# A change to a kernel

A Trainium2 kernel in Tile for eight cores. Each change is traced through the code before it is run; then its result is given, and at the end why.

## The inputs

From the reference program:

~~~python
kernel_name = 'mk_seq_postln_d1_jaxref_r4_859797'
~~~

The reference program's inputs, by name, type and shape, before any split over the cores:

~~~text
L0_attn_x: bfloat16 [2, 1024, 512]
L0_attn_Wq: bfloat16 [512, 512]
L0_attn_bq: bfloat16 [512]
L0_attn_Wk: bfloat16 [128, 512]
L0_attn_bk: bfloat16 [128]
L0_attn_Wv: bfloat16 [128, 512]
L0_attn_bv: bfloat16 [128]
L0_attn_Wo: bfloat16 [512, 512]
L0_attn_bo: bfloat16 [512]
L0_ffn_gate_w: bfloat16 [1408, 512]
L0_ffn_up_w: bfloat16 [1408, 512]
L0_ffn_down_w: bfloat16 [512, 1408]
L0_ffn_gate_s: bfloat16 [1408]
L0_ffn_up_s: bfloat16 [1408]
L0_ffn_down_s: bfloat16 [512]
~~~

## The kernel

This version passes the check below. Parts that the changes do not touch are left out, as marked.

~~~python
from collections import deque
import numpy as np
import concourse.bass as bass
import concourse.tile as tile
from concourse import mybir
from concourse.libnrt import PhysicalAddress, get_dma_mask_from_physical, logical_to_physical_core_id
F32 = mybir.dt.float32
BF = mybir.dt.bfloat16
FH = mybir.dt.float16
U32 = mybir.dt.uint32
I32 = mybir.dt.int32
AF = mybir.ActivationFunctionType
OP = mybir.AluOpType
AX = mybir.AxisListType
P = 128
D = 512
INTER = 1408
NI = INTER // P
SEQ = 1024
QW = 0.4
def input_shard_spec():
    return {"L0_attn_x": ("core_a", None, None)}
def _tables():
    inv = 1.0 / 10000.0 ** (np.arange(0, 16, 2, dtype=np.float32) / np.float32(16))
    ang = np.arange(SEQ, dtype=np.float32)[:, None] * inv[None, :].astype(np.float32)
    c = np.concatenate([np.cos(ang), np.cos(ang)], -1)
    s = np.concatenate([-np.sin(ang), np.sin(ang)], -1)
    cs = np.stack([c, s], 1).astype(np.float32)
    return np.ascontiguousarray(cs.reshape(8, P, 32).transpose(1, 0, 2))
def kernel(tc, ins, outs):
# ... lines 31 to 36 left out
    with ExitStack() as es, nc.allow_low_precision(reason="bf16 and fp16 operands"), nc.allow_non_contiguous_dma(reason="broadcast rows"):
        con = es.enter_context(tc.sbuf_pool(name="con", bufs=1))
        wk = es.enter_context(tc.sbuf_pool(name="wk", bufs=2))
        pp = es.enter_context(tc.sbuf_pool(name="pp", bufs=8))
        ps_s = es.enter_context(tc.psum_pool(name="ps_s", bufs=1))
        ps_o = es.enter_context(tc.psum_pool(name="ps_o", bufs=2))
        ps_m = es.enter_context(tc.psum_pool(name="ps_m", bufs=2))
        wkT = con.tile([P, 4, 128], BF, name="wkT")
        wkn = con.tile([P, D], BF, name="wkn")
        wvn = con.tile([P, D], BF, name="wvn")
        wvT = con.tile([P, 4, 128], BF, name="wvT")
        wqT = [con.tile([P, 4, 256], BF, name=f"wqT{h}") for h in range(2)]
        woT = con.tile([P, 4, D], BF, name="woT")
        gT = con.tile([P, 4, INTER], BF, name="gT")
        uT = con.tile([P, 4, INTER], BF, name="uT")
        dT = con.tile([P, NI, D], BF, name="dT")
        xT0 = [con.tile([P, 4, 256], BF, name=f"xT0{j}") for j in range(2)]
        xT1 = con.tile([P, 4, 512], BF, name="xT1")
        xoT = [con.tile([P, 4, P], BF, name=f"xoT{t}") for t in range(2)]
        xown = [con.tile([P, D], BF, name=f"xown{t}") for t in range(2)]
        xob = [con.tile([P, D], BF, name=f"xob{t}") for t in range(2)]
        csq = con.tile([P, 2, 2, 16], F32, name="csq")
        cs = con.tile([P, 8, 2, 16], F32, name="cs")
        idh = con.tile([P, P], FH, name="idh")
        idb = con.tile([P, P], BF, name="idb")
        brow = con.tile([P, 768], BF, name="brow")
        bo_b = con.tile([P, D], BF, name="bo_b")
        zero = con.tile([P, P], BF, name="zero")
        ones = con.tile([P, P], BF, name="ones")
        warm = con.tile([P, 512], BF, name="warm")
        gs_b = con.tile([P, INTER], BF, name="gs_b")
        us_b = con.tile([P, INTER], BF, name="us_b")
        qB = con.tile([P, 256], F32, name="qB")
        ds_b = con.tile([P, D], BF, name="ds_b")
        dsh = con.tile([P, D], BF, name="dsh")
        Kn = [con.tile([P, 4, 2, 4, 32], FH, name=f"Kn{u}") for u in range(2)]
        Vn = [con.tile([P, 4, 8, 32], BF, name=f"Vn{u}") for u in range(2)]
        Qn = [con.tile([P, 2, 4, 4, 32], FH, name=f"Qn{t}") for t in range(2)]
        Qt = [con.tile([P, 2, 4, 32], FH, name=f"Qt{t}") for t in range(2)]
        KT = [con.tile([P, 2, 256], FH, name=f"KT{u}") for u in range(4)]
        QT = [[con.tile([P, 4, P], FH, name=f"QT{t}{g}") for g in range(2)] for t in range(2)]
        SUM = con.tile([P, 2, 2, 16], F32, name="SUM")
        onat = [con.tile([P, D], BF, name=f"onat{t}") for t in range(2)]
        n2 = [con.tile([P, 32], F32, name=f"n2_{t}") for t in range(2)]
        top = [con.tile([P, 1], F32, name=f"top_{t}") for t in range(2)]
        oh = [con.tile([P, 32], F32, name=f"oh_{t}") for t in range(2)]
        noh = [con.tile([P, 32], F32, name=f"noh_{t}") for t in range(2)]
        otop = [con.tile([P, D], BF, name=f"otop{t}") for t in range(2)]
        gath = [con.tile([P, 7, D], BF, name=f"gath{t}") for t in range(2)]
        x1c = [con.tile([P, D], BF, name=f"x1c{t}") for t in range(2)]
        z20 = con.tile([P, D], F32, name="z20")
        oT1 = con.tile([P, 4, P], BF, name="oT1")
        eps = con.tile([P, 1], F32, name="eps")
        mhalf = con.tile([P, 1], F32, name="mhalf")
        okb = con.tile([P, 2, 32], BF, name="okb")
        flag = con.tile([1, 1], I32, name="flag")
        res = [con.tile([P, D], BF, name=f"res{t}") for t in range(2)]
# ... lines 94 to 130 left out
        junk = wk.tile([P, 1], BF, name="junk")
        nc.scalar.activation(junk[:], warm[:, 0:1], AF.Exp)
        now = [-900.0]
        dve_end = [900.0]
        class Dve:
            def __getattr__(self, name):
                op = getattr(nc.vector, name)
                def call(*a, **k):
                    src = a[1] if len(a) > 1 and hasattr(a[1], "dtype") else a[0]
                    n = 1
                    for d in src.shape[1:]:
                        n *= d
                    fast = name == "tensor_copy" and src.dtype not in (F32, U32, I32)
                    dve_end[0] = max(dve_end[0], now[0] + 400) + n * (0.52 if fast else 1.05) + (200 if n <= 64 else 110)
                    return op(*a, **k)
                return call
        dve = Dve()
        def after_dve(more=0):
            return dve_end[0] + 250 + more
        cols = [0]
        def mm(out, lhsT, rhs, start, stop, **kw):
            n = 1
            for d in rhs.shape[1:]:
                n *= d
            cols[0] += n
            nc.tensor.matmul(out, lhsT=lhsT, rhs=rhs, start=start, stop=stop, **kw)
        def tr(out, in_, ident):
            cols[0] += P
            nc.tensor.transpose(out, in_, ident)
        def kv_mm(u, ps, h, tiles=(0, 1, 2, 3)):
            w = wkT if h == 0 else wvT
            for n, i in enumerate(tiles):
                xs = xT1[:, :, i * P : (i + 1) * P] if u else xT0[i // 2][:, :, (i % 2) * P : (i % 2 + 1) * P]
                for kt in range(4):
                    mm(ps[:, n, :], xs[:, kt, :], w[:, kt, :], kt == 0, False)
                mm(ps[:, n, :], ones[:], brow[:, 512 + h * 128 : 640 + h * 128], False, True)
        def v_copy(u, ps, eng):
            eng(Vn[u][:, :, :, 0:16], ps[:].rearrange("p t (h d) -> p t h d", d=16))
        def k_rope(u, ps, i0=0, n=4, between=None):
            kin = ps.rearrange("p t (h d) -> p t h d", d=16)
            ct = cs[:, 4 * u + i0 : 4 * u + i0 + n]
            t1 = wk.tile([P, 4, 8, 16], FH, name="t1")[:, 0:n]
            t2 = wk.tile([P, 4, 8, 16], FH, name="t2")[:, 0:n]
            dve.tensor_tensor(t2[:, :, :, 0:8], kin[:, :, :, 8:16], ct[:, :, 1, 0:8].unsqueeze(2).to_broadcast([P, n, 8, 8]), OP.mult)
            dve.tensor_tensor(t2[:, :, :, 8:16], kin[:, :, :, 0:8], ct[:, :, 1, 8:16].unsqueeze(2).to_broadcast([P, n, 8, 8]), OP.mult)
            dve.tensor_tensor(t1, kin, ct[:, :, 0].unsqueeze(2).to_broadcast([P, n, 8, 16]), OP.mult)
            if between:
                between()
            kout = Kn[u][:, i0 : i0 + n].rearrange("p t g j d -> p t (g j) d")[:, :, :, 0:16]
            dve.tensor_tensor(kout, t1, t2, OP.add)
        def k_tr(u, i0, pt):
            for i in range(2):
                for gg in range(2):
                    tr(pt[:, gg, i, :], Kn[u][:, i0 + i, gg].rearrange("p j d -> p (j d)"), idh[:])
        def k_copy(u, pt, eng):
            eng(KT[u][:].rearrange("p g (t k) -> p g t k", k=P), pt)
        def x_tr(t, pt):
            for kt in range(4):
                tr(pt[:, kt, :], xown[t][:, kt * P : (kt + 1) * P], idb[:])
            dve.tensor_copy(xoT[t][:], pt)
        def q_mm(t, gg, ps):
            for kt in range(4):
                mm(ps, xoT[t][:, kt, :], wqT[gg][:, kt, :], (kt == 0), False)
            mm(ps, ones[:], brow[:, gg * 256 : (gg + 1) * 256], False, True)
        def q_rope(t, gg, src):
            qin = src.rearrange("p (h d) -> p h d", d=16)
            t1 = wk.tile([P, 16, 16], FH, name="tq1")
            t2 = wk.tile([P, 16, 16], FH, name="tq2")
            dve.tensor_tensor(t2[:, :, 0:8], qin[:, :, 8:16], csq[:, t, 1, 0:8].unsqueeze(1).to_broadcast([P, 16, 8]), OP.mult)
            dve.tensor_tensor(t2[:, :, 8:16], qin[:, :, 0:8], csq[:, t, 1, 8:16].unsqueeze(1).to_broadcast([P, 16, 8]), OP.mult)
            dve.tensor_tensor(t1[:], qin, csq[:, t, 0].unsqueeze(1).to_broadcast([P, 16, 16]), OP.mult)
            a = t1[:].rearrange("p (j r) d -> p j r d", r=4)
            b = t2[:].rearrange("p (j r) d -> p j r d", r=4)
            o = Qn[t][:, gg].rearrange("p r j d -> p j r d")[:, :, :, 0:16]
            dve.tensor_tensor(o, a, b, OP.add)
        def qheads(t):
            return Qn[t][:].rearrange("p g r j d -> p (g r j) d")
        def q_norm(t, sq):
            dve.tensor_reduce(n2[t][:], sq[:], AX.X, OP.add)
            dve.tensor_reduce(top[t][:], n2[t][:], AX.X, OP.max)
        def q_shift(t):
            dve.tensor_reduce(top[t][:], n2[t][:], AX.X, OP.max)
            ohm = wk.tile([P, 32], F32, name="ohm")
            dve.tensor_scalar(ohm[:], n2[t][:], top[t][:], -30000.0, OP.is_ge, OP.mult)
            dve.scalar_tensor_tensor(qheads(t)[:, :, 16:17], n2[t][:].unsqueeze(2), -QW, ohm[:].unsqueeze(2), OP.mult, OP.add)
        def q_tr(t, gg, pt):
            for r in range(4):
                tr(pt[:, r, :], Qn[t][:, gg, r].rearrange("p j d -> p (j d)"), idh[:])
        def q_copy(t, gg, pt, eng):
            eng(QT[t][gg][:], pt)
        steps = [(0, 0, c) for c in range(4)] + [(0, 1, c) for c in range(8)] + [(0, 0, c) for c in range(4, 8)]
        steps += [(1, gg, c) for gg in range(2) for c in range(8)]
        def unit(m):
            return steps[m][0] * 2 + steps[m][1]
        def scores(m, h):
            t, gg, c = steps[m]
            s = ps_s.tile([P, 2, 512], F32, tag="sa" if h == 0 else "sb", name="pss")
            for i in range(2):
                j = 2 * h + i
                nc.tensor.matmul(
                    s[:, i, :],
                    lhsT=KT[c // 2][32 * j : 32 * j + 32, gg, (c % 2) * P : (c % 2 + 1) * P],
                    rhs=QT[t][gg][32 * j : 32 * j + 32].rearrange("p r q -> p (r q)"),
                    start=True, stop=True,
                )
            now[0] += 904
            e = pp.tile([P, 2, 512], BF, tag="e", name="e")
            nc.scalar.activation(e[:], s[:], AF.Exp, scale=0.25)
            return e
        qtt = con.tile([P, 2, 2, P], FH, name="qtt")
        mxt = con.tile([P, 2, 2], F32, name="mxt")
        qdone, locked = [0], [False]
        otile = {}
        obs = {}
        ready = [False, False]
        def get_o(m):
            if unit(m) not in otile:
                otile[unit(m)] = ps_o.tile([P, 512], F32, tag="o", name="pso")
            return otile[unit(m)]
        def pv(m, ea, eb):
            t, gg, c = steps[m]
            o = get_o(m)
            for j in range(4):
                e = ea if j < 2 else eb
                nc.tensor.matmul(
                    o[32 * j : 32 * j + 32, :],
                    lhsT=Vn[c // 4][:, c % 4, gg * 4 + j, :],
                    rhs=e[:, j % 2, :],
                    start=(c == 0), stop=(c == 7), tile_position=(0, 32 * j), skip_group_check=True,
                )
        def gen_kvq():
            pt = ps_m.tile([P, 4, P], BF, tag="m", name="psx1")
            x_tr(1, pt[:])
            yield 0
            pk1 = ps_m.tile([P, 4, 128], F32, tag="m", name="psk1")
# ... lines 266 to 268 left out
            k_rope(1, pk1[:])
            kdone = after_dve()
            yield 0
            ps = ps_m.tile([P, D], F32, tag="m", name="psq")
            q_mm(1, 0, ps[:, 0:256])
            yield 0
            q_mm(1, 1, ps[:, 256:512])
            q_rope(1, 0, ps[:, 0:256])
            yield min(kdone, 10500)
            pt = ps_m.tile([P, 2, 2, 2, P], FH, tag="m", name="pskt1")
            for i in range(2):
                k_tr(1, 2 * i, pt[:, i])
            for i in range(2):
                k_copy(2 + i, pt[:, i], dve.tensor_copy)
            kdone = after_dve()
            q_rope(1, 1, ps[:, 256:512])
            top_head(0)
            yield min(kdone, 14000)
            pv1 = ps_m.tile([P, 4, 128], F32, tag="m", name="psv1")
            kv_mm(1, pv1[:, 0:2], 1, (0, 1))
            yield 0
            kv_mm(1, pv1[:, 2:4], 1, (2, 3))
            v_copy(1, pv1, dve.tensor_copy)
            yield 0
        def gen_k0b():
            kv_mm(0, pv0[:, 2:4], 1, (2, 3))
            v_copy(0, pv0, dve.tensor_copy)
            yield 0
            ptb = ps_m.tile([P, 2, 2, P], FH, tag="m", name="pskt0b")
            k_tr(0, 2, ptb)
            k_copy(1, ptb[:], dve.tensor_copy)
            q_rope(0, 1, qB[:])
            qdone[0] = after_dve()
            yield 0
        def gen_q0b():
            yield min(qdone[0], 5000)
            pt = ps_m.tile([P, 4, P], FH, tag="m", name="psqt")
            q_tr(0, 1, pt)
            q_copy(0, 1, pt[:], dve.tensor_copy)
            yield 0
        def top_head(t):
            dve.tensor_scalar(oh[t][:], n2[t][:], top[t][:], None, OP.is_ge)
            q = qheads(t)[:, :, 0:16]
            qm = wk.tile([P, 2, 4, 4, 16], FH, name="qm")
            dve.tensor_tensor(qm[:].rearrange("p g r j d -> p (g r j) d"), q, oh[t][:].unsqueeze(2).to_broadcast([P, 32, 16]), OP.mult)
            for gg in range(2):
                dve.tensor_reduce(Qt[t][:, gg, :, 0:16], qm[:, gg].rearrange("p r j d -> p j d r"), AX.X, OP.add)
        def top_scores(t, h):
            ps = ps_m.tile([P, 512], F32, tag="m", name=f"pstops{h}")
            for i in range(2):
                for gg in range(2):
                    mm(ps[:, i * 256 : (i + 1) * 256], qtt[:, t, gg, :], KT[2 * h + i][:, gg, :], (gg == 0), (gg == 1))
            dve.tensor_reduce(mxt[:, t, h : h + 1], ps[:], AX.X, OP.max)
            return ps
        def gen_tops():
            q = qheads(1)[:, :, 0:16]
            sq = wk.tile([P, 32, 16], BF, name="sq1")
            dve.tensor_tensor(sq[:], q, q, OP.mult)
            q_norm(1, sq)
            top_head(1)
            yield after_dve()
            pt = ps_m.tile([P, 2, 2, P], FH, tag="m", name="pstop")
            for t in (1, 0):
                for gg in range(2):
                    tr(pt[:, t, gg, :], Qt[t][:, gg].rearrange("p j d -> p (j d)"), idh[:])
            dve.tensor_copy(qtt[:], pt[:])
            yield after_dve()
            for h in range(2):
                top_scores(1, h)
                yield 0
            mt = wk.tile([P, 1], F32, name="mt")
            dve.tensor_tensor(mt[:], mxt[:, 1, 0:1], mxt[:, 1, 1:2], OP.max)
            free = after_dve()
            a = wk.tile([P, 32], F32, name="sa")
            dve.tensor_scalar(a[:], n2[1][:], QW, None, OP.mult)
            b = wk.tile([P, 32], F32, name="sb")
            dve.scalar_tensor_tensor(b[:], a[:], mt[:], oh[1][:], OP.subtract, OP.mult)
            dve.tensor_tensor(qheads(1)[:, :, 16:17], b[:].unsqueeze(2), a[:].unsqueeze(2), OP.subtract)
            done = after_dve()
            yield free
            locked[0] = True
            tops = [top_scores(0, 0)]
            yield done
            pt = ps_o.tile([P, 2, 4, P], FH, tag="o", name="psqt")
            for gg in range(2):
                q_tr(1, gg, pt[:, gg])
            for gg in range(2):
                q_copy(1, gg, pt[:, gg], dve.tensor_copy)
            yield 0
            tops.append(top_scores(0, 1))
            yield 0
            ready[1] = True
            t = 0
            dve.tensor_scalar(noh[t][:], n2[t][:], top[t][:], None, OP.is_lt)
            nm = wk.tile([P, 1], F32, name="nm")
            dve.tensor_scalar(nm[:], mxt[:, t, 0:1], mxt[:, t, 1:2], -0.25, OP.max, OP.mult)
            yield 0
            et = wk.tile([P, 2, 512], BF, name="et")
            for h in range(2):
                nc.scalar.activation(et[:, h, :], tops[h][:], AF.Exp, bias=nm[:], scale=0.25)
            locked[0] = False
            extra[0] = 1800
            yield max(after_dve(), now[0]) + 2000
            pt = ps_m.tile([P, 8, P], BF, tag="m", name="pset")
            for c in range(8):
                tr(pt[:, c, :], et[:, c // 4, (c % 4) * P : (c % 4 + 1) * P], idb[:])
            eT = wk.tile([P, 8, P], BF, name="eT")
            dve.tensor_copy(eT[:], pt[:])
            yield after_dve()
            po = ps_m.tile([P, 8, 17], F32, tag="m", name="psot")
            for c in range(8):
                mm(po[:], eT[:, c, :], Vn[c // 4][:, c % 4, :, 0:17], (c == 0), (c == 7))
                if c == 3:
                    yield 0
            rt = wk.tile([P, 8], F32, name="rt")
            dve.reciprocal(rt[:], po[:, :, 16])
            ot = wk.tile([P, 8, 16], BF, name="ot")
            dve.tensor_tensor(ot[:], po[:, :, 0:16], rt[:].unsqueeze(2).to_broadcast([P, 8, 16]), OP.mult)
            for gg in range(2):
                a = ot[:, gg * 4 : gg * 4 + 4].unsqueeze(2).to_broadcast([P, 4, 4, 16])
                w = oh[t][:, gg * 16 : gg * 16 + 16].rearrange("p (r j) -> p j r", r=4).unsqueeze(3).to_broadcast([P, 4, 4, 16])
                dve.tensor_tensor(otop[t][:, gg * 256 : (gg + 1) * 256].rearrange("p (j r d) -> p j r d", r=4, d=16), a, w, OP.mult)
            ready[0] = True
            yield 0
        def gen_fin(t, gg, apart):
            ob = obs[t * 2 + gg]
            yield after_dve()
            while apart and not ready[0]:
                yield None
            pt = ps_m.tile([P, 4, 4, 32], BF, tag="m", name="psob")
            for r in range(4):
                tr(pt[:, r].rearrange("p j d -> p (j d)"), ob[:, r * P : (r + 1) * P], idb[:])
            dve.tensor_copy(SUM[:, t, gg, :].rearrange("p (r j) -> p r j", r=4), pt[:, :, :, 16])
            rec = wk.tile([P, 16], F32, name="rec")
            dve.tensor_scalar(rec[:], SUM[:, t, gg, :], 1e-35, None, OP.max)
            dve.reciprocal(rec[:], rec[:])
            if apart:
                dve.tensor_tensor(rec[:], rec[:], noh[t][:, gg * 16 : gg * 16 + 16], OP.mult)
            ov_ = onat[t][:, gg * 256 : (gg + 1) * 256]
            dve.tensor_tensor(
                ov_.rearrange("p (j r d) -> p r j d", r=4, d=16), pt[:, :, :, 0:16],
                rec[:].rearrange("p (r j) -> p r j", r=4).unsqueeze(3).to_broadcast([P, 4, 4, 16]), OP.mult)
            if apart:
                dve.tensor_tensor(ov_, ov_, otop[t][:, gg * 256 : (gg + 1) * 256], OP.add)
            yield after_dve()
        def rsqrt_dve(var):
            v = wk.tile([P, 1], F32, name="rs_v")
            dve.tensor_scalar(v[:], var, 1e-5, None, OP.add)
            b = wk.tile([P, 1], U32, name="rs_b")
            dve.tensor_scalar(b[:], v[:].bitcast(U32), 1, None, OP.logical_shift_right)
            y = wk.tile([P, 1], F32, name="rs_y")
            dve.tensor_scalar(y[:].bitcast(I32), b[:].bitcast(I32), -1.0, float(0x5F3759DF), OP.mult, OP.add)
            for _ in range(2):
                a = wk.tile([P, 1], F32, name="rs_a")
                dve.tensor_scalar(a[:], y[:], y[:], v[:], OP.mult, OP.mult)
                dve.tensor_scalar(a[:], a[:], -0.5, 1.5, OP.mult, OP.add)
                y2 = wk.tile([P, 1], F32, name="rs_y")
                dve.tensor_scalar(y2[:], y[:], a[:], None, OP.mult)
                y = y2
            return y
        def ln_stats(zs, how="pool"):
            st = wk.tile([P, len(zs), 6], F32, name=f"st{len(zs)}")
            for i, z in enumerate(zs):
                dve.bn_stats(st[:, i, :], z)
            mv = wk.tile([P, 2], F32, name="mv")
            dve.bn_aggr(mv[:], st[:])
            if how == "dve":
                return mv, rsqrt_dve(mv[:, 1:2])
            if how == "act":
                nm = wk.tile([P, 1], F32, name="nm1")
                dve.tensor_scalar(nm[:], mv[:, 0:1], -1.0, None, OP.mult)
                lv = wk.tile([P, 1], F32, name="rs_l")
                nc.scalar.activation(lv[:], mv[:, 1:2], AF.Ln, bias=eps[:])
                y = wk.tile([P, 1], F32, name="rs_y")
                nc.scalar.activation(y[:], lv[:], AF.Exp, scale=-0.5)
                return mv, y, nm
            y = wk.tile([P, 1], F32, name="rs_y")
            v = wk.tile([P, 1], F32, name="rs_v")
            nc.gpsimd.tensor_scalar(v[:], mv[:, 1:2], 1e-5, None, OP.add)
            nc.gpsimd.tensor_tensor(y[:], v[:], mhalf[:], OP.pow)
            return mv, y
        def ln_apply(dst, z, mv, y):
            dve.tensor_scalar(dst, z, mv[:, 0:1], y[:], OP.subtract, OP.mult)
        def lnorm(dst, z, how="pool"):
            ln_apply(dst, z, *ln_stats([z], how))
        def trans4(dst, src):
            pt = ps_m.tile([P, 4, P], BF, tag="m", name="pst4")
            for kt in range(4):
                tr(pt[:, kt, :], src[:, kt * P : (kt + 1) * P], idb[:])
            dve.tensor_copy(dst, pt[:])
        def gen_ln1(t):
            oT = wk.tile([P, 4, P], BF, name="oT")
            trans4(oT[:], onat[t])
            yield after_dve()
            ps = ps_m.tile([P, D], F32, tag="m", name="psy")
            for kt in range(4):
                mm(ps[:], oT[:, kt, :], woT[:, kt, :], (kt == 0), (kt == 3))
                if kt == 1:
                    yield 0
            z = wk.tile([P, D], F32, name="z")
            dve.tensor_tensor(z[:], ps[:], xob[t][:], OP.add)
            lnorm(x1c[t][:], z[:], "dve")
            yield after_dve()
        def silu_gate(pg, n):
            th = wk.tile([P, 4, P], F32, name="th")
            nc.scalar.activation(th[:, 0:n], pg[:, 0:n], AF.Tanh, scale=0.5)
            sg = wk.tile([P, 4, P], F32, name="sg", bufs=3)
            dve.scalar_tensor_tensor(sg[:, 0:n], th[:, 0:n], 1.0, pg[:, 0:n], OP.add, OP.mult)
            return sg
        def gen_ffn(t, z2):
            x1T = wk.tile([P, 4, P], BF, name="x1T")
            trans4(x1T[:], x1c[t])
            yield after_dve()
            hT = wk.tile([P, NI, P], BF, name="hT")
            for i0 in range(0, NI, 4):
                n = min(4, NI - i0)
                pg = ps_m.tile([P, 4, P], F32, tag="m", name="psg")
                pu = ps_m.tile([P, 4, P], F32, tag="m", name="psu")
                for (pw, w) in ((pg, gT), (pu, uT)):
                    for i in range(n):
                        for kt in range(4):
                            mm(pw[:, i, :], w[:, kt, (i0 + i) * P : (i0 + i + 1) * P], x1T[:, kt, :], (kt == 0), (kt == 3))
                            if kt % 2 == 1:
                                yield 0
                        if pw is pu and i == 0:
                            sg = silu_gate(pg, n)
                        if pw is pu and i == n - 1:
                            dve.tensor_tensor(hT[:, i0 : i0 + n, :], sg[:, 0:n], pu[:, 0:n], OP.mult)
            yield after_dve()
            pf = ps_m.tile([P, D], F32, tag="m", name="psf")
            mm(pf[:], idb[:], x1c[t][:], True, False)
            for i in range(NI):
                mm(pf[:], hT[:, i, :], dT[:, i, :], False, (i == NI - 1))
                yield 0
            nc.scalar.copy(z2, pf[:])
            yield 0
        def safe_rows(t):
            sm = SUM[:, t].rearrange("p g h -> p (g h)")
            ge = wk.tile([P, 32], F32, name="okge")
            nc.gpsimd.tensor_scalar(ge[:], sm, 1e-30, None, OP.is_ge)
            if t == 0:
                nc.gpsimd.tensor_tensor(ge[:], ge[:], noh[0][:], OP.mult)
            le = wk.tile([P, 32], F32, name="okle")
            nc.gpsimd.tensor_scalar(le[:], sm, 1e34, None, OP.is_le)
            nc.gpsimd.tensor_tensor(okb[:, t, :], ge[:], le[:], OP.mult)
        def gen_safe0():
            safe_rows(0)
            yield 0
        def gen_ot1():
            pt = ps_m.tile([P, 2, P], BF, tag="m", name="psot1")
            for kt in range(2):
                tr(pt[:, kt, :], onat[1][:, kt * P : (kt + 1) * P], idb[:])
            dve.tensor_copy(oT1[:, 0:2, :], pt[:])
            yield 0
        def folds():
            for t in range(2):
                nc.gpsimd.tensor_tensor(xob[t][:], xown[t][:], bo_b[:], OP.add)
            for kt in range(4):
                nc.gpsimd.tensor_tensor(gT[:, kt, :], gT[:, kt, :], gs_b[:], OP.mult)
            for kt in range(4):
                nc.gpsimd.tensor_tensor(uT[:, kt, :], uT[:, kt, :], us_b[:], OP.mult)
            nc.gpsimd.tensor_scalar(dsh[:], ds_b[:], 0.5, None, OP.mult)
            for i in range(NI):
                nc.gpsimd.tensor_tensor(dT[:, i, :], dT[:, i, :], dsh[:], OP.mult)
            for t in range(2):
                nc.gpsimd.memset(gath[t][:], 0.0)
        nc.vector.tensor_copy(idb[:], idh[:])
        wt = ps_s.tile([P, 2, 512], F32, tag="sa", name="pswarm")
        def dummy(n):
            for _ in range(n):
                nc.tensor.matmul(wt[:, 1, :], lhsT=zero[:], rhs=warm[:], start=True, stop=True)
        def w_tr(dst, w):
            pt = ps_o.tile([P, 4, P], BF, tag="o", name="pswt")
            for kt in range(4):
                tr(pt[:, kt, :], w[:, kt * P : (kt + 1) * P], idb[:])
            nc.scalar.copy(dst[:], pt[:])
        dummy(6)
        ptx = ps_m.tile([P, 4, P], BF, tag="m", name="psx0")
        x_tr(0, ptx[:])
        dummy(2)
        psqa = ps_o.tile([P, 512], F32, tag="o", name="psqa")
        psqb = ps_s.tile([P, 2, 512], F32, tag="sb", name="psqb")
# ... lines 551 to 554 left out
        sq0 = wk.tile([P, 2, 4, 4, 16], F32, name="sq0")
        nc.scalar.copy(qB[:], psqb[:, 0, 0:256])
        for gg, src in ((1, qB[:]), (0, psqa[:, 0:256])):
            nc.scalar.activation(sq0[:, gg].rearrange("p r j d -> p j r d"), src.rearrange("p (j r d) -> p j r d", r=4, d=16), AF.Square)
        nc.scalar.dma_start(xown[1][:], xr[bass.ds(blk * 2 + 1, 1), :, :].rearrange("a p d -> p (a d)"))
        def n2_half(gg):
            nc.vector.tensor_reduce(n2[0][:, gg * 16 : gg * 16 + 16], sq0[:, gg].rearrange("p r j d -> p (r j) d"), AX.X, OP.add)
        n2_half(1)
        nc.gpsimd.memset(Kn[1][:], 0.0)
        nc.gpsimd.memset(Kn[1][:, :, :, :, 16:17], 1.0)
        nc.gpsimd.memset(Kn[1][:, :, :, :, 17:18], 64.0)
        nc.gpsimd.memset(Vn[1][:], 1.0)
        nc.gpsimd.memset(Qt[0][:], 0.0)
        nc.gpsimd.memset(Qn[1][:], 0.0)
        nc.gpsimd.memset(Qt[1][:], 0.0)
        dummy(2)
        pka = ps_m.tile([P, 2, 128], F32, tag="m", name="psk0a")
        kv_mm(0, pka, 0, (0, 1))
        k_rope(0, pka[:], 0, 2, lambda: n2_half(0))
        pkb = ps_m.tile([P, 2, 128], F32, tag="m", name="psk0b")
# ... lines 575 to 577 left out
        pta = ps_s.tile([P, 2, 2, P], FH, tag="sb", name="pskt0a")
# ... lines 579 to 581 left out
        ptq = ps_o.tile([P, 4, P], FH, tag="o", name="psqt0")
        q_tr(0, 0, ptq)
        q_copy(0, 0, ptq[:], nc.vector.tensor_copy)
        pv0 = ps_m.tile([P, 4, 128], F32, tag="m", name="psv0")
        kv_mm(0, pv0[:, 0:2], 1, (0, 1))
        k_rope(0, pkb[:], 2, 2)
        folds()
        lanes = []
        def slot(m):
            for l in list(lanes):
                if l[1] > now[0] or (locked[0] and l is not main):
                    continue
                n = next(l[0], "end")
                print('DBG', m, round(now[0]), lanes.index(l), n, round(dve_end[0]))
                if n == "end":
                    lanes.remove(l)
                    continue
                if n is not None:
                    l[1] = n
                    return True
            return False
        lag, extra = [0.0], [0]
        def window(m, h):
            c0, w0 = cols[0], lag[0]
            def work():
                return w0 + (cols[0] - c0) / 1.95
            while work() < 330 and slot(m):
                pass
            short = (880 if m < 2 else 560) + extra[0] - (cols[0] - c0)
            extra[0] = 0
            while short > 64 and w0 < 400:
                o = get_o(m)
                first = not started.get(unit(m))
                n = min(512, max(short, 128))
                nc.tensor.matmul(o[:, 0:n], lhsT=zero[:], rhs=warm[:, 0:n], start=first, stop=first, skip_group_check=True)
                short -= n
            lag[0] = max(0.0, work() - 584)
        def chain(*gs):
            for g in gs:
                yield from g
        started = {}
        now[0], dve_end[0] = -900.0, 900.0
        main = [chain(gen_k0b(), gen_q0b(), gen_kvq(), gen_tops()), 0]
        lanes.append(main)
        es_ = {}
        es_[0] = (scores(0, 0), scores(0, 1))
        for m in range(32):
# ... lines 629 to 634 left out
            if m % 2 == 1:
                for mm_ in (m - 1, m):
                    pv(mm_, *es_.pop(mm_))
                started[unit(m)] = True
                lag[0] += 535
            if steps[m][2] == 7 and m < 31:
                ob = wk.tile([P, 512], BF, name="ob", bufs=3)
                dve.tensor_copy(ob[:], otile[unit(m)][:])
                obs[unit(m)] = ob
                if unit(m) == 1:
                    lanes.append([gen_fin(0, 1, True), 0])
                elif unit(m) == 0:
                    lanes.append([chain(gen_fin(0, 0, True), gen_safe0(), gen_ln1(0), gen_ffn(0, z20[:])), 0])
                else:
                    lanes.insert(0, [chain(gen_fin(1, 0, False), gen_ot1()), 0])
        def fill(n):
            c0 = cols[0]
            while lanes and cols[0] - c0 < n:
                for l in lanes:
                    l[1] = 0
                slot(32)
        obt = wk.tile([P, 512], BF, name="obt")
        nc.scalar.copy(obt[:], otile[3][:])
        z1 = [ps_s.tile([P, 2, 512], F32, tag=tg, name="psz") for tg in ("sa", "sb")]
        for h in range(2):
            zh = z1[h][:, 0, 0:256]
            mm(zh, idb[:], xob[1][:, h * 256 : (h + 1) * 256], True, False)
            for kt in range(2):
                mm(zh, oT1[:, kt, :], woT[:, kt, h * 256 : (h + 1) * 256], False, False)
        pt = ps_o.tile([P, 4, 4, 32], BF, tag="o", name="psob")
        for r in range(4):
            tr(pt[:, r].rearrange("p j d -> p (j d)"), obt[:, r * P : (r + 1) * P], idb[:])
        rec = wk.tile([P, 4, 4], F32, name="recf")
        nc.vector.reciprocal(rec[:], pt[:, :, :, 16])
        nc.vector.tensor_tensor(
            onat[1][:, 256:512].rearrange("p (j r d) -> p r j d", r=4, d=16), pt[:, :, :, 0:16],
            rec[:].unsqueeze(3).to_broadcast([P, 4, 4, 16]), OP.mult)
        nc.vector.tensor_copy(SUM[:, 1, 1, :].rearrange("p (r j) -> p r j", r=4), pt[:, :, :, 16])
        safe_rows(1)
        fill(1800)
        pt = ps_o.tile([P, 2, P], BF, tag="o", name="psot1")
        for kt in range(2):
            tr(pt[:, kt, :], onat[1][:, (kt + 2) * P : (kt + 3) * P], idb[:])
        nc.scalar.copy(oT1[:, 2:4, :], pt[:])
        nc.scalar.preload_act_table_set("natural_log_exp_and_others")
        fill(600)
        for h in range(2):
            for kt in (2, 3):
                mm(z1[h][:, 0, 0:256], oT1[:, kt, :], woT[:, kt, h * 256 : (h + 1) * 256], False, kt == 3)
        def ln_halves(dst, zs, mv, y, nm):
            nmy = wk.tile([P, 1], F32, name="nmy")
            nc.scalar.activation(nmy[:], nm[:], AF.Identity, scale=y[:])
            nc.scalar.activation(dst[:, 256:512], zs[1], AF.Identity, bias=nmy[:], scale=y[:])
            ln_apply(dst[:, 0:256], zs[0], mv, y)
        zs = [z1[h][:, 0, 0:256] for h in range(2)]
        stats = ln_stats(zs, "act")
        pc = ps_o.tile([1, 64], F32, tag="o", name="pscnt")
        nc.tensor.matmul(pc[:], lhsT=warm[:, 0:1], rhs=okb[:].rearrange("p t h -> p (t h)"), start=True, stop=True)
        nc.vector.tensor_reduce(flag[:], pc[:], AX.X, OP.add)
        ln_halves(x1c[1], zs, *stats)
        nc.scalar.preload_act_table_set("silu_and_others")
        fill(3000)
        x1T = wk.tile([P, 4, P], BF, name="x1T")
        trans4(x1T[:], x1c[1])
        fill(1 << 30)
        hT = wk.tile([P, NI, P], BF, name="hT")
        chunks = [(0, 4), (4, 4), (8, 3)]
        pgs = [po_.tile([P, 4, P], F32, tag=tg, name="psg") for po_, tg in ((ps_m, "m"), (ps_m, "m"), (ps_o, "o"))]
        pus = [ps_s.tile([P, 2, 512], F32, tag="sa", name="psu"), ps_s.tile([P, 2, 512], F32, tag="sb", name="psu"), ps_o.tile([P, 512], F32, tag="o", name="psu")]
        pus = [pus[0][:, 0, :], pus[1][:, 0, :], pus[2][:]]
        pus = [a.rearrange("p (i q) -> p i q", q=P) for a in pus]
        def proj(pw, w, i0, n):
            for i in range(n):
                for kt in range(4):
                    mm(pw[:, i, :], w[:, kt, (i0 + i) * P : (i0 + i + 1) * P], x1T[:, kt, :], (kt == 0), (kt == 3))
        sgs = []
        for (i0, n), pg in zip(chunks, pgs):
            proj(pg, gT, i0, n)
            sg = wk.tile([P, 4, P], F32, name="sg", bufs=3)
            nc.scalar.activation(sg[:, 0:n], pg[:, 0:n], AF.Silu)
            sgs.append(sg)
            if i0 == 0:
                lnorm(res[0][:], z20[:])
        nc.scalar.preload_act_table_set("natural_log_exp_and_others")
        for (i0, n), pu, sg in zip(chunks, pus, sgs):
            proj(pu, uT, i0, n)
            nc.vector.scalar_tensor_tensor(hT[:, i0 : i0 + n, :], sg[:, 0:n], 2.0, pu[:, 0:n], OP.mult, OP.mult)
        pf = [ps_m.tile([P, 256], F32, tag="m", name="psf") for h in range(2)]
        for h in range(2):
            mm(pf[h][:], idb[:], x1c[1][:, h * 256 : (h + 1) * 256], True, False)
            for i in range(8):
                mm(pf[h][:], hT[:, i, :], dT[:, i, h * 256 : (h + 1) * 256], False, False)
# ... lines 727 to 732 left out
        with tc.If(good < P * 63):
            for t in range(2):
                nc.vector.memset(qheads(t)[:, :, 16:18], 0.0)
                mxs = wk.tile([P, 32, 2], F32, name="mxs")
                for rnd in range(2):
                    for gg in range(2):
                        pt = ps_m.tile([P, 4, P], FH, tag="m", name="psqf")
# ... lines 740 to 743 left out
                    for gg in range(2):
                        for r in range(4):
                            for j in range(4):
                                for h in range(2):
                                    ps = ps_m.tile([P, 512], F32, tag="m", name="psmx")
# ... lines 749 to 757 left out
                    mneg = wk.tile([P, 32], F32, name="mneg")
# ... lines 759 to 762 left out
                for gg in range(2):
# ... lines 764 to 767 left out
                    ob = wk.tile([P, 512], BF, name="ob", bufs=3)
# ... lines 769 to 775 left out
                rs = wk.tile([P, D], BF, name="rs")
# ... lines 777 to 800 left out
~~~

## The check

Each version is built for the chip and then run in the instruction-level simulator with its race detector on. The run must end, and the outputs must be finite and agree with the reference within bounds. A version can fail by a data race, a semaphore race, a deadlock, NaN or inf, wrong values, a read of memory that it has not written, or a refusal by the build. The simulator fills memory that was never written with NaN and refuses most reads of bytes that still belong to an earlier tile. Tile gives a tile its slot at its first write; tiles of one tag take their slots in the order in which the code first writes them, while other ready work may be reordered; a deadlock over slots is found when the kernel is built. The race detector takes semaphore waits and drains, with what follows from them, as order. Queue order serves between TensorE's matmuls and transposes, except in the row-tile case below; on another engine it does not order a compute instruction's write after an earlier compute instruction's read, whatever the distance. It also counts as data races, when nothing orders them, two engines on one PSUM bank and 32-partition quadrant, reads included; two matmuls from different row tiles of one tiling mode into one bank and quadrant; and two Pool instructions in which different Q7 cores both read or both write the same 16 partitions, the cores being counted from each operand's start partition. A wait on an engine's compute instruction covers its earlier compute instructions. Most reads of SBUF or PSUM bytes last written under another tensor's name are refused, padding included.

## Change 1, to the kernel above

~~~diff
--- before.py
+++ after.py
@@ -282,10 +282,12 @@
                 k_copy(2 + i, pt[:, i], dve.tensor_copy)
             kdone = after_dve()
             q_rope(1, 1, ps[:, 256:512])
-            top_head(0)
             yield min(kdone, 14000)
             pv1 = ps_m.tile([P, 4, 128], F32, tag="m", name="psv1")
             kv_mm(1, pv1[:, 0:2], 1, (0, 1))
+            yield 0
+            top_tr(0)
+            qdone[0] = after_dve()
             yield 0
             kv_mm(1, pv1[:, 2:4], 1, (2, 3))
             v_copy(1, pv1, dve.tensor_copy)
@@ -305,6 +307,7 @@
             pt = ps_m.tile([P, 4, P], FH, tag="m", name="psqt")
             q_tr(0, 1, pt)
             q_copy(0, 1, pt[:], dve.tensor_copy)
+            top_head(0)
             yield 0
         def top_head(t):
             dve.tensor_scalar(oh[t][:], n2[t][:], top[t][:], None, OP.is_ge)
@@ -320,74 +323,77 @@
                     mm(ps[:, i * 256 : (i + 1) * 256], qtt[:, t, gg, :], KT[2 * h + i][:, gg, :], (gg == 0), (gg == 1))
             dve.tensor_reduce(mxt[:, t, h : h + 1], ps[:], AX.X, OP.max)
             return ps
+        def top_tr(t):
+            pt = ps_m.tile([P, 2, P], FH, tag="m", name="pstop")
+            for gg in range(2):
+                tr(pt[:, gg, :], Qt[t][:, gg].rearrange("p j d -> p (j d)"), idh[:])
+            dve.tensor_copy(qtt[:, t], pt[:])
         def gen_tops():
             q = qheads(1)[:, :, 0:16]
             sq = wk.tile([P, 32, 16], BF, name="sq1")
             dve.tensor_tensor(sq[:], q, q, OP.mult)
             q_norm(1, sq)
+            yield qdone[0]
+            locked[0] = True
+            tops = [top_scores(0, 0)]
+            yield 0
+            tops.append(top_scores(0, 1))
+            dve.tensor_scalar(noh[0][:], n2[0][:], top[0][:], None, OP.is_lt)
+            nm = wk.tile([P, 1], F32, name="nm")
+            dve.tensor_scalar(nm[:], mxt[:, 0, 0:1], mxt[:, 0, 1:2], -0.25, OP.max, OP.mult)
+            done = after_dve()
             top_head(1)
-            yield after_dve()
-            pt = ps_m.tile([P, 2, 2, P], FH, tag="m", name="pstop")
-            for t in (1, 0):
-                for gg in range(2):
-                    tr(pt[:, t, gg, :], Qt[t][:, gg].rearrange("p j d -> p (j d)"), idh[:])
-            dve.tensor_copy(qtt[:], pt[:])
-            yield after_dve()
+            headed = after_dve()
+            yield done
+            et = wk.tile([P, 2, 512], BF, name="et")
             for h in range(2):
-                top_scores(1, h)
-                yield 0
+                nc.scalar.activation(et[:, h, :], tops[h][:], AF.Exp, bias=nm[:], scale=0.25)
+            locked[0] = False
+            extra[0] = 1800
+            done = now[0] + 3000
+            yield headed
+            top_tr(1)
+            tdone = after_dve()
+            yield done
+            pt = ps_m.tile([P, 8, P], BF, tag="m", name="pset")
+            for c in range(8):
+                tr(pt[:, c, :], et[:, c // 4, (c % 4) * P : (c % 4 + 1) * P], idb[:])
+            eT = wk.tile([P, 8, P], BF, name="eT")
+            dve.tensor_copy(eT[:], pt[:])
+            edone = after_dve()
+            yield tdone
+            top_scores(1, 0)
+            yield edone
+            top_scores(1, 1)
             mt = wk.tile([P, 1], F32, name="mt")
             dve.tensor_tensor(mt[:], mxt[:, 1, 0:1], mxt[:, 1, 1:2], OP.max)
-            free = after_dve()
             a = wk.tile([P, 32], F32, name="sa")
             dve.tensor_scalar(a[:], n2[1][:], QW, None, OP.mult)
             b = wk.tile([P, 32], F32, name="sb")
             dve.scalar_tensor_tensor(b[:], a[:], mt[:], oh[1][:], OP.subtract, OP.mult)
             dve.tensor_tensor(qheads(1)[:, :, 16:17], b[:].unsqueeze(2), a[:].unsqueeze(2), OP.subtract)
-            done = after_dve()
-            yield free
-            locked[0] = True
-            tops = [top_scores(0, 0)]
+            done = min(after_dve(), 26000)
+            yield 0
+            po = ps_m.tile([P, 8, 17], F32, tag="m", name="psot")
+            for c in range(8):
+                mm(po[:], eT[:, c, :], Vn[c // 4][:, c % 4, :, 0:17], (c == 0), (c == 7))
+                if c == 3:
+                    yield 0
             yield done
             pt = ps_o.tile([P, 2, 4, P], FH, tag="o", name="psqt")
             for gg in range(2):
                 q_tr(1, gg, pt[:, gg])
             for gg in range(2):
                 q_copy(1, gg, pt[:, gg], dve.tensor_copy)
-            yield 0
-            tops.append(top_scores(0, 1))
-            yield 0
             ready[1] = True
-            t = 0
-            dve.tensor_scalar(noh[t][:], n2[t][:], top[t][:], None, OP.is_lt)
-            nm = wk.tile([P, 1], F32, name="nm")
-            dve.tensor_scalar(nm[:], mxt[:, t, 0:1], mxt[:, t, 1:2], -0.25, OP.max, OP.mult)
-            yield 0
-            et = wk.tile([P, 2, 512], BF, name="et")
-            for h in range(2):
-                nc.scalar.activation(et[:, h, :], tops[h][:], AF.Exp, bias=nm[:], scale=0.25)
-            locked[0] = False
-            extra[0] = 1800
-            yield max(after_dve(), now[0]) + 2000
-            pt = ps_m.tile([P, 8, P], BF, tag="m", name="pset")
-            for c in range(8):
-                tr(pt[:, c, :], et[:, c // 4, (c % 4) * P : (c % 4 + 1) * P], idb[:])
-            eT = wk.tile([P, 8, P], BF, name="eT")
-            dve.tensor_copy(eT[:], pt[:])
-            yield after_dve()
-            po = ps_m.tile([P, 8, 17], F32, tag="m", name="psot")
-            for c in range(8):
-                mm(po[:], eT[:, c, :], Vn[c // 4][:, c % 4, :, 0:17], (c == 0), (c == 7))
-                if c == 3:
-                    yield 0
             rt = wk.tile([P, 8], F32, name="rt")
             dve.reciprocal(rt[:], po[:, :, 16])
             ot = wk.tile([P, 8, 16], BF, name="ot")
             dve.tensor_tensor(ot[:], po[:, :, 0:16], rt[:].unsqueeze(2).to_broadcast([P, 8, 16]), OP.mult)
             for gg in range(2):
                 a = ot[:, gg * 4 : gg * 4 + 4].unsqueeze(2).to_broadcast([P, 4, 4, 16])
-                w = oh[t][:, gg * 16 : gg * 16 + 16].rearrange("p (r j) -> p j r", r=4).unsqueeze(3).to_broadcast([P, 4, 4, 16])
-                dve.tensor_tensor(otop[t][:, gg * 256 : (gg + 1) * 256].rearrange("p (j r d) -> p j r d", r=4, d=16), a, w, OP.mult)
+                w = oh[0][:, gg * 16 : gg * 16 + 16].rearrange("p (r j) -> p j r", r=4).unsqueeze(3).to_broadcast([P, 4, 4, 16])
+                dve.tensor_tensor(otop[0][:, gg * 256 : (gg + 1) * 256].rearrange("p (j r d) -> p j r d", r=4, d=16), a, w, OP.mult)
             ready[0] = True
             yield 0
         def gen_fin(t, gg, apart):
@@ -395,7 +401,7 @@
             yield after_dve()
             while apart and not ready[0]:
                 yield None
-            pt = ps_m.tile([P, 4, 4, 32], BF, tag="m", name="psob")
+            pt = ps_o.tile([P, 4, 4, 32], BF, tag="o", name="psob")
             for r in range(4):
                 tr(pt[:, r].rearrange("p j d -> p (j d)"), ob[:, r * P : (r + 1) * P], idb[:])
             dve.tensor_copy(SUM[:, t, gg, :].rearrange("p (r j) -> p r j", r=4), pt[:, :, :, 16])
@@ -411,6 +417,27 @@
             if apart:
                 dve.tensor_tensor(ov_, ov_, otop[t][:, gg * 256 : (gg + 1) * 256], OP.add)
             yield after_dve()
+        def gen_fin0():
+            while not ready[0]:
+                yield None
+            pt = ps_m.tile([P, 2, 4, 4, 32], BF, tag="m", name="psob")
+            for gg in range(2):
+                for r in range(4):
+                    tr(pt[:, gg, r].rearrange("p j d -> p (j d)"), obs[gg][:, r * P : (r + 1) * P], idb[:])
+            sums = pt[:].rearrange("p g r j d -> p (g r j) d")[:, :, 16]
+            den = wk.tile([P, 32], F32, name="den")
+            dve.tensor_scalar(den[:], sums, 1e-35, None, OP.max)
+            rec = wk.tile([P, 32], F32, name="rec0")
+            dve.reciprocal(den[:], den[:])
+            dve.tensor_tensor(rec[:], noh[0][:], den[:], OP.mult)
+            for gg in range(2):
+                dve.tensor_tensor(
+                    onat[0][:, gg * 256 : (gg + 1) * 256].rearrange("p (j r d) -> p r j d", r=4, d=16), pt[:, gg, :, :, 0:16],
+                    rec[:, gg * 16 : gg * 16 + 16].rearrange("p (r j) -> p r j", r=4).unsqueeze(3).to_broadcast([P, 4, 4, 16]), OP.mult)
+            dve.tensor_tensor(onat[0][:], onat[0][:], otop[0][:], OP.add)
+            done = after_dve()
+            dve.tensor_copy(SUM[:, 0].rearrange("p g h -> p (g h)"), sums)
+            yield done
         def rsqrt_dve(var):
             v = wk.tile([P, 1], F32, name="rs_v")
             dve.tensor_scalar(v[:], var, 1e-5, None, OP.add)
@@ -461,13 +488,12 @@
             trans4(oT[:], onat[t])
             yield after_dve()
             ps = ps_m.tile([P, D], F32, tag="m", name="psy")
+            mm(ps[:], idb[:], xob[t][:], True, False)
             for kt in range(4):
-                mm(ps[:], oT[:, kt, :], woT[:, kt, :], (kt == 0), (kt == 3))
+                mm(ps[:], oT[:, kt, :], woT[:, kt, :], False, (kt == 3))
                 if kt == 1:
                     yield 0
-            z = wk.tile([P, D], F32, name="z")
-            dve.tensor_tensor(z[:], ps[:], xob[t][:], OP.add)
-            lnorm(x1c[t][:], z[:], "dve")
+            lnorm(x1c[t][:], ps[:], "dve")
             yield after_dve()
         def silu_gate(pg, n):
             th = wk.tile([P, 4, P], F32, name="th")
@@ -515,7 +541,7 @@
             safe_rows(0)
             yield 0
         def gen_ot1():
-            pt = ps_m.tile([P, 2, P], BF, tag="m", name="psot1")
+            pt = ps_o.tile([P, 2, P], BF, tag="o", name="psot1")
             for kt in range(2):
                 tr(pt[:, kt, :], onat[1][:, kt * P : (kt + 1) * P], idb[:])
             dve.tensor_copy(oT1[:, 0:2, :], pt[:])
@@ -604,18 +630,19 @@
         def window(m, h):
             c0, w0 = cols[0], lag[0]
             def work():
-                return w0 + (cols[0] - c0) / 1.95
-            while work() < 330 and slot(m):
+                return w0 + (cols[0] - c0) / 1.9
+            while work() < (560 if m >= 8 else 420) and slot(m):
                 pass
             short = (880 if m < 2 else 560) + extra[0] - (cols[0] - c0)
+            short = min(short, int((570 - work()) * 1.9) + extra[0])
             extra[0] = 0
-            while short > 64 and w0 < 400:
+            while short > 64:
                 o = get_o(m)
                 first = not started.get(unit(m))
                 n = min(512, max(short, 128))
                 nc.tensor.matmul(o[:, 0:n], lhsT=zero[:], rhs=warm[:, 0:n], start=first, stop=first, skip_group_check=True)
                 short -= n
-            lag[0] = max(0.0, work() - 584)
+            lag[0] = max(0.0, work() - 570)
         def chain(*gs):
             for g in gs:
                 yield from g
@@ -636,16 +663,14 @@
                 for mm_ in (m - 1, m):
                     pv(mm_, *es_.pop(mm_))
                 started[unit(m)] = True
-                lag[0] += 535
+                lag[0] += 550
             if steps[m][2] == 7 and m < 31:
                 ob = wk.tile([P, 512], BF, name="ob", bufs=3)
                 dve.tensor_copy(ob[:], otile[unit(m)][:])
                 obs[unit(m)] = ob
-                if unit(m) == 1:
-                    lanes.append([gen_fin(0, 1, True), 0])
-                elif unit(m) == 0:
-                    lanes.append([chain(gen_fin(0, 0, True), gen_safe0(), gen_ln1(0), gen_ffn(0, z20[:])), 0])
-                else:
+                if unit(m) == 0:
+                    lanes.append([chain(gen_fin0(), gen_safe0(), gen_ln1(0), gen_ffn(0, z20[:])), 0])
+                elif unit(m) == 2:
                     lanes.insert(0, [chain(gen_fin(1, 0, False), gen_ot1()), 0])
         def fill(n):
             c0 = cols[0]
~~~

### Trace

1. Hunks in order.
   - gen_kvq: `top_head(0)` leaves; `top_tr(0)` and `qdone[0] = after_dve()` go between the two `pv1` halves (tag "m").
   - gen_q0b: gains `top_head(0)` (oh, qm, Qt[0]).
   - `top_tr`: new helper, one "m" tile of [P,2,P] FH, writes `qtt[:, t]`.
   - gen_tops: reordered; t=0 scores and exps first, then t=1; `psqt` stays in tag "o"; `po` now stays open across `psqt`.
   - gen_fin and gen_ot1: their PSUM tiles move from "m" to "o".
   - gen_fin0: new; one "m" tile [P,2,4,4,32] BF, new wk tiles `den` and `rec0`.
   - gen_ln1: residual added by an identity matmul, `z` gone.
   - window: constants and filler limits. Main loop: lanes for units 0 and 2 only, lag 550.

2. Moved `top_head(0)`. It reads n2[0], top[0] and Qn[0], both groups. `q_rope(0, 1, qB[:])` is in gen_k0b, which precedes gen_q0b in the chain. The group 0 rope and the call that sets top[0] are not printed, but the printed `q_tr(0, 0, ptq)` comes before the lanes start and transposes the shifted column, so the set-up ahead of it is the natural place; the body of `q_shift` computes `top`. Qt[0] is memset whole, then columns 0:16 are written. The reader is `top_tr(0)`, in gen_kvq, later. Tile draws the DVE to PE dependency.

3. Does `top_tr(0)` find a slot while `pv1` is open? Tag "m" has 2 slots. Before it, psq's last reader is `q_rope(1, 1, ...)` and pskt1's are the two `k_copy` calls, all already issued. So pv1 takes one slot and pstop the other. The second half of pv1 needs no new slot. The transposes write another bank, so the has_written bits of pv1 are untouched. Within pv1 each n-slice completes its group before the next `start`, whose clear keeps data, as the Trainium skill's PSUM page states.

4. Shapes: `pt[:, gg, :]` is [P,128] FH; `qtt[:, t]` is [P,2,P], matching `pt[:]`. All of qtt is written: t=0 by the first call, t=1 by the second, each before its `top_scores`.

5. Is Vn[1] issued before `pv` of m=8, the first c=4 step, which the m=9 iteration issues? The resume limit is 14000. With 904 per scores call, `now` is near 14000 around m=6 to 7. First half of pv1: 2*5*128 = 1280 columns, 673 at 1.9. From lag 0 this ends the window with lag 103. Next window: top_tr adds 256 columns, giving 238, below 420, so the second half and v_copy follow. Two windows suffice, and the m=8 windows remain. For KT[2] the limit is 10500, near m=4 to 5, ahead of its m=8 use. The columns ahead of it total about 9000, against roughly 11000 available in the first seven iterations. The loop lines that call window and scores are left out, so this is an estimate, and it is not worse than before since the slot threshold rose from 330 to 420.

6. gen_tops slots. tops[0] and tops[1] hold both "m" slots while `locked` stops other lanes. They are released by the two ACT exps, which need `nm` from DVE, fed by both reductions. `noh[0]` is written there too. None of that needs another "m" tile. Then pstop, pset, two t=1 score tiles and po follow one another, each predecessor read by DVE or ACT before the next-but-one needs its slot. No circular wait appears.

7. po stays open across `yield done` and psqt. No other "m" user exists then: the unit 1 lane was removed, and gen_fin0 starts with `while not ready[0]: yield None`. `ready[0]` is set after po's last read. A None yield leaves the slot loop moving to the next lane, so it does not spin.

8. Can psqt in "o" deadlock? Units 0 and 1 hold both slots until unit 1's `ob` copy at m=11. Even if psqt were coded slightly earlier, that copy depends only on pv and exps, not on psqt, and may be scheduled ahead. Rough times put psqt near 26000, about m=14, with unit 1 gone. Unit 2's tile is first written after the m=15 copy in code order.

9. QT[1] before scores(16): `done = min(after_dve(), 26000)` caps one wait. The chain takes about: tops at m=8 to 9, exps near 20000, pset near 23500, t=1 scores near 25000, psqt near m=14. This is the tight spot. `ready[1]` has no printed reader; lines 629 to 634 are left out and could be its only use. The flag is set after both q_copy calls.

10. b and the shift: `a`, `b` and the write of column 16 of Qn[1] come before q_tr(1). mxt[:, 1] has both halves from the two t=1 calls. Values are as before.

11. gen_fin0. The tile is 1024 bf16 elements, 2048 bytes, one bank. Transposes are 2-byte, 128 wide, aligned pairs. `sums` in (g r j) order matches `noh` and SUM's (g, h=4r+j). `obs[gg]` keys 0 and 1 are units (0,0) and (0,1); ob has 3 buffers and units 1, 0, 2 fill exactly three. A masked head has sum 0, den 1e-35, reciprocal 1e35, times noh 0 gives 0: finite. Only one PSUM input enters each DVE op. Both onat halves are written before the added otop; otop covers both gg. SUM[:,0] is written before gen_safe0 reads it.

12. gen_fin(1,0) and gen_ot1 in "o": from m=24, unit 3 holds one slot, psob and then psot1 share the other after unit 2's copy. The lane goes to the front and has eight iterations, so oT1[:, 0:2] is written before the tail matmuls.

13. gen_ln1: `mm(ps[:], idb[:], xob[t][:], True, False)` writes all 512 columns, then four matmuls accumulate without start and kt==3 stops. idb is bf16 like xob. bn_stats and tensor_scalar read F32 PSUM, legal for VectorE. ps is one open slot while trans4's tile has been read.

14. window fillers: `start=first` only before the unit's first pv; afterwards zeros accumulate onto set bits. A filler before the first pv is cleared by c==0 start in all four quadrants. `short` capped by a negative number skips the loop. Filler precedes the `ob` copy of the same unit.

15. Space: `z` (2 KiB, two buffers) goes, two small tiles come; nothing grows materially.

16. Weighing: no certain fault found. The riskiest new order is QT[1] before scores(16), with the 26000 cap on one wait. The riskiest slot use, po open across yields, is closed by `while not ready[0]`. The forecast is a pass.

Verdict before the run: it passes the check (chance of passing: 77 in 100).

### Result

The version passed the check.

## Why change 1 passed

A near version deadlocked:

~~~text
concourse.bass_interp.DeadlockException: Deadlock detected!
Tile psob_1065 (needed by I-1066, InstMatmult from kernel.py::159) is waiting for a slot of tag 'm' of pool 'ps_m' (bufs=2); all of that tag's slots are held by psg_1020, psu_1021.
If the tiles on a line above must be live at the same time, raise bufs= for their tag or give some of them another tag.
Core 0, ins I-1067, InstMatmult from kernel.py::159 deadlocked waiting for instruction I-1066, InstMatmult from kernel.py::159 to start in instruction I-1067
Core 0, ins I-1068, InstMatmult from kernel.py::159 deadlocked waiting for instruction I-1066, InstMatmult from kernel.py::159 to start in instruction I-1068
[cut]
~~~

From that version to this one:

~~~diff
--- before.py
+++ after.py
@@ -402,5 +402,5 @@
             while apart and not ready[0]:
                 yield None
-            pt = ps_m.tile([P, 4, 4, 32], BF, tag="m", name="psob")
+            pt = ps_o.tile([P, 4, 4, 32], BF, tag="o", name="psob")
             for r in range(4):
                 tr(pt[:, r].rearrange("p j d -> p (j d)"), ob[:, r * P : (r + 1) * P], idb[:])
@@ -421,5 +421,4 @@
             while not ready[0]:
                 yield None
-            yield after_dve()
             pt = ps_m.tile([P, 2, 4, 4, 32], BF, tag="m", name="psob")
             for gg in range(2):
@@ -430,5 +429,6 @@
             dve.tensor_scalar(den[:], sums, 1e-35, None, OP.max)
             rec = wk.tile([P, 32], F32, name="rec0")
-            dve.tensor_tensor(rec[:], noh[0][:], den[:], OP.divide)
+            dve.reciprocal(den[:], den[:])
+            dve.tensor_tensor(rec[:], noh[0][:], den[:], OP.mult)
             for gg in range(2):
                 dve.tensor_tensor(
@@ -489,11 +489,10 @@
             yield after_dve()
             ps = ps_m.tile([P, D], F32, tag="m", name="psy")
+            mm(ps[:], idb[:], xob[t][:], True, False)
             for kt in range(4):
-                mm(ps[:], oT[:, kt, :], woT[:, kt, :], (kt == 0), (kt == 3))
+                mm(ps[:], oT[:, kt, :], woT[:, kt, :], False, (kt == 3))
                 if kt == 1:
                     yield 0
-            z = wk.tile([P, D], F32, name="z")
-            dve.tensor_tensor(z[:], ps[:], xob[t][:], OP.add)
-            lnorm(x1c[t][:], z[:], "dve")
+            lnorm(x1c[t][:], ps[:], "dve")
             yield after_dve()
         def silu_gate(pg, n):
@@ -543,5 +542,5 @@
             yield 0
         def gen_ot1():
-            pt = ps_m.tile([P, 2, P], BF, tag="m", name="psot1")
+            pt = ps_o.tile([P, 2, P], BF, tag="o", name="psot1")
             for kt in range(2):
                 tr(pt[:, kt, :], onat[1][:, kt * P : (kt + 1) * P], idb[:])
~~~

The riskiest place is the lane that `lanes.insert(0, [chain(gen_fin(1, 0, False), gen_ot1()), 0])` puts in front while `gen_ffn` may be midway. `gen_ffn` keeps `psg` and `psu` across yields. Tag 'm' has two slots, and `psg` is released only after the reads in `silu_gate`, which the code issues after the first four matmuls of `psu`. The `yield 0` line runs twice between the first write of `psu` and that call.

In the near version `psob` was `ps_m`, tag "m". The message says "all of that tag's slots are held by psg_1020, psu_1021". Since `gen_ffn` follows `gen_fin0` in its own chain, this `psob` is that of `gen_fin(1, 0, False)`. Its first write precedes the reads that would free a slot. Only at those two yields are both slots held with the reads that free `psg` still uncoded.

Here that `psob` and, for the same hazard, `psot1` use `ps_o`, tag "o"; the `psob` of `gen_fin0` stays in "m". Only unit 3's `pso` competes there, once unit 2's is copied to `ob`. By the check's text a tile gets its slot at its first write, and tiles of one tag are first written in code order. Why the later reads of `psg` did not run ahead of the waiting `psob` is not printed.

The starting kernel had the same "m" tile and the same insertion. No printed line guards it, so its protection was likely timing. Moving only one of the two tiles is not run.

On a chip. No chip run of this version is shown, and a pass in the simulator leaves that open.

The trace in hindsight. Step 12 reached the right place: it follows `psob` and `psot1` through "o" with unit 3's tile. It did not say why leaving "m" mattered; the `psg`/`psu` pair across lanes is missing from it. The fallback in step 8, that unit 1's copy "may be scheduled ahead" of `psqt`, is not safe to lean on: in the near version the reads of `psg` did not depend on `psob` either, and they did not run ahead. Recounts hold: 1280 columns give 673, then lag 103, and work 238 after `top_tr`; the work ahead of `pv1` is 8960 columns if the left-out `pk1` matmuls are 2560 of them; m=24 to 31 is eight iterations. Steps 2, 5, 8 and 9 lean on unprinted lines or estimates. In step 5, "not worse than before" weighs only the threshold and leaves out lag 550 for 535, carry 570 for 584 and the 256 added columns. The pass settles the doubts on `Vn[1]`, `QT[1]` and `ready[1]` for this build.

To carry over. When a change reorders or retimes generator lanes that share a two-slot PSUM tag, check each yield where one lane holds both slots with a releasing read still uncoded, and whether another lane can first write a tile of that tag there.
